# A change to a kernel

A Trainium2 kernel in raw Bass. Each change is traced through the code before it is run; then its result is given, and at the end why.

## The inputs

From the reference program:

~~~python
kernel_name = 'mk_prb_d2_jaxref_r4_91a37f'
~~~

The reference program's inputs, by name, type and shape:

~~~text
L0_attn_x: float32 [1, 4096, 256]
L0_attn_Wq: float32 [1024, 256]
L0_attn_Wk: float32 [1024, 256]
L0_attn_Wv: float32 [1024, 256]
L0_attn_Wo: float32 [256, 1024]
L0_attn_Wg: float32 [16, 256]
L0_attn_Wb: float32 [16, 256]
L0_attn_cq_w: float32 [1024, 1, 4]
L0_attn_cq_b: float32 [1024]
L0_attn_ck_w: float32 [1024, 1, 4]
L0_attn_ck_b: float32 [1024]
L0_attn_cv_w: float32 [1024, 1, 4]
L0_attn_cv_b: float32 [1024]
L0_ffn_router_w: float32 [16, 256]
L0_ffn_router_bias: float32 [16]
L0_ffn_up_proj: float32 [16, 256, 128]
L0_ffn_gate_proj: float32 [16, 256, 128]
L0_ffn_down_proj: float32 [16, 128, 256]
L0_ffn_sh_gate: float32 [256, 256]
L0_ffn_sh_up: float32 [256, 256]
L0_ffn_sh_down: float32 [256, 256]
L1_attn_Wq: float32 [256, 256]
L1_attn_bq: float32 [256]
L1_attn_Wk: float32 [256, 256]
L1_attn_bk: float32 [256]
L1_attn_Wv: float32 [256, 256]
L1_attn_bv: float32 [256]
L1_attn_Wo: float32 [256, 256]
L1_attn_bo: float32 [256]
L1_ffn_router_prob: float32 [4, 512, 4]
L1_ffn_norm_w: float32 [256]
L1_ffn_norm_b: float32 [256]
L1_ffn_q_w: float32 [256, 256]
L1_ffn_q_b: float32 [256]
L1_ffn_k_w: float32 [256, 256]
L1_ffn_k_b: float32 [256]
L1_ffn_v_w: float32 [256, 256]
L1_ffn_v_b: float32 [256]
L1_ffn_o_w: float32 [256, 256]
L1_ffn_o_b: float32 [256]
~~~

## The kernel

This version passes the check below. Parts that the changes do not touch are left out, as marked.

~~~python
from contextlib import ExitStack
import numpy as np
import concourse.bass as bass
from concourse import mybir
F32 = mybir.dt.float32
F16 = mybir.dt.float16
U32 = mybir.dt.uint32
ALU = mybir.AluOpType
ACT = mybir.ActivationFunctionType
AX = mybir.AxisListType
P = 128
T = 4096
# ... lines 13 to 18 left out
NPAIR = H0 * KD // P
C = 64
NCH = T // C
CPB = BLK // C
LEVELS = 6
# ... lines 24 to 37 left out
def shape_constants():
    p = np.arange(P)
    half, s = p // C, p % C
    t = np.arange(C)
    eye = np.eye(P)
    same_head = (half[:, None] == half[None, :]).astype(float)
    running = same_head * (s[:, None] <= s[None, :])
    tri = (s[:, None] <= t[None, :]).astype(float)
    future = np.where(tri > 0, 0.0, -1e30)
    doublings = []
    for n in range(LEVELS):
# ... lines 49 to 58 stand in the diff
    keep = np.zeros((P, KC, EX))
    for e in range(EX):
        for c in range(KC):
            keep[:, c, e] = (c * P + p) < (D >> e)
    parts["keep"] = keep.reshape(P, KC * EX)
    parts.update({
        "ones": np.ones((P, P)),
        "before": (p[:, None] < p[None, :]).astype(float),
        "tile_ends": np.tile(np.arange(NT) * P, (P, 1)).astype(float),
        "experts_up_to": (p[:, None] <= np.arange(NE)[None, :]) * (p[:, None] < NE) * 1.0,
        "slots_before": np.tile((p[:, None] < np.arange(NE)[None, :]) * (p[:, None] < NE) * float(P), (1, NT)),
        "tiles_before": np.repeat((p[:, None] < np.arange(NT)[None, :]) * (p[:, None] < NT) * 1.0, NE, 1),
        "slot_tile": np.tile(np.arange(SLOT_TILES), (P, 1)).astype(float),
# ... lines 72 to 76 left out
    return np.ascontiguousarray(np.concatenate(list(parts.values()), 1).astype(np.float32))
# ... lines 78 to 85 left out
def wait_apart(eng, g, *waits):
    values = [eng.to_reg(value) for _, value in waits]
    eng.wait_ge(g.const_in, 16)
    for (sem, _), value in zip(waits, values):
        eng.wait_ge(sem, value)
def phase_norm_router(nc, g, ctx):
    def sb(name, shape, dt=F32):
        return ctx.enter_context(nc.sbuf_tensor(name, shape, dt))
    def ps(name, shape):
        return ctx.enter_context(nc.psum_tensor(name, shape, F32))
    sems = []
    def sem(name):
        sems.append(ctx.enter_context(nc.semaphore(name)))
        return sems[-1]
# ... lines 100 to 133 left out
    z_gates = sb("z_gates", [P, NCH, 2 * NPAIR])
    log_decay = sb("log_decay", [P, NCH, NPAIR])
    CPT = P // NPAIR
    sums_t = sb("sums_t", [P, NCH // CPT, P])
    z_abs = sb("z_abs", [P, NCH, NPAIR])
    z_exp = sb("z_exp", [P, NCH, NPAIR])
    z_ln = sb("z_ln", [P, NCH, NPAIR])
    b_exp = sb("b_exp", [P, NCH, NPAIR])
# ... lines 142 to 153 left out
        sem(s) for s in ("tile_sum_d", "tile_sum_s", "sum_before_d", "n_tok_d", "n_tok_s", "above_d", "n_tile_d", "n_tile_b_d"))
    last_tile_d, last_tile_s, done_by_d, owner_d, owner_s, slot_mm, picked_d, slot_d, slot_s = (
        sem(s) for s in ("last_tile_d", "last_tile_s", "done_by_d", "owner_d", "owner_s", "slot_mm", "picked_d", "slot_d", "slot_s"))
# ... lines 157 to 161 left out
    def _(sp):
        sp.dma_start(g.const[:], g.const_d[:, 0:EARLY_COLS]).then_inc(g.const_in, 16)
# ... lines 164 to 176 left out
        for q in range(NCH // CPT):
            for h in range(2):
                sp.dma_start(g.sums_d[q * CPT:(q + 1) * CPT, h, :].rearrange("c (n t) -> c n t", t=C),
                             sums_t[:, q, h * C:(h + 1) * C]).then_inc(sums_out, 16)
        sp.wait_ge(rows_out, 16 * NB)
        sp.wait_ge(sums_out, 16 * 2 * (NCH // CPT))
    @block.vector
    def _(dve):
# ... lines 185 to 187 left out
        dve.wait_ge(g.const_in, 16)
# ... lines 189 to 194 left out
        def normalise(i):
# ... lines 196 to 198 left out
            for r in range(G):
                v.tensor_scalar(xn[:, r, :], x_all[:, bass.ds(i * G + r, 1), :].rearrange("p a d -> p (a d)"),
                                mean_var[:, r, 0:1], rstd[:, r:r + 1], ALU.subtract, ALU.mult).then_inc(xn_d, 1)
        def add_bias(i):
            dve.wait_ge(lin_d, i + 1)
            v.tensor_tensor(logits[:], p_logits[:, 0:G * NE].rearrange("p (r e) -> p r e", r=G),
                            spread(router_b[:].unsqueeze(1), [P, G, NE]), ALU.add).then_inc(logit_d, 1)
        def route(i):
# ... lines 207 to 210 left out
            v.tensor_tensor(gap[:], top[:, :, 1], top[:, :, 0], ALU.subtract).then_inc(gap_d, 1)
# ... lines 212 to 216 left out
            v.tensor_scalar(total[:], gap_e[:], 1.0, None, ALU.add).then_inc(wt_d, 1)
# ... lines 218 to 220 left out
            v.tensor_scalar(g.weight[:, bass.ds(i * G, G), 0], share[:], 0.5, None, ALU.mult).then_inc(wt_d, 1)
            dve.wait_ge(wt_d, i * 5 + 4)
            v.tensor_tensor(g.weight[:, bass.ds(i * G, G), 1], g.weight[:, bass.ds(i * G, G), 0], gap_e[:], ALU.mult).then_inc(wt_d, 1)
# ... lines 224 to 237 left out
        v.tensor_tensor(both[:], chosen[0][:], chosen[1][:], ALU.add).then_inc(both_d, 1)
        zg, zb = z_gates[:, :, 0:NPAIR], z_gates[:, :, NPAIR:]
        dve.wait_ge(z_d, NB)
        v.scalar_tensor_tensor(z_abs[:], zg, -1.0, zg, ALU.mult, ALU.max).then_inc(tail_v, 1)
        dve.wait_ge(tail_a, 2)
        v.scalar_tensor_tensor(log_decay[:], zg, 0.0, z_ln[:], ALU.min, ALU.subtract).then_inc(tail_v, 1)
        dve.wait_ge(tail_a, 3)
        v.tensor_scalar(b_exp[:], b_exp[:], 1.0, None, ALU.add).then_inc(tail_v, 1)
        dve.wait_ge(tail_v, 3)
        v.reciprocal(g.beta[:], b_exp[:]).then_inc(tail_v, 1)
        def slots():
# ... lines 249 to 252 left out
            v.tensor_tensor(sum_before[:], late_c("tiles_before")[0:NT, :].rearrange("p (r e) -> p r e", e=NE),
                            spread(tile_sum[:].unsqueeze(1), [NT, NT, NE]), ALU.mult).then_inc(sum_before_d, 1)
# ... lines 255 to 259 left out
            v.tensor_reduce(n_tile[:], above[:], AX.X, ALU.add).then_inc(n_tile_d, 1)
            dve.wait_ge(n_tile_d, 1)
            v.tensor_scalar(n_tile_b[:], late_c("ones")[0:NE, :], n_tile[:], None, ALU.mult).then_inc(n_tile_b_d, 1)
# ... lines 263 to 267 left out
            for k in range(TOPK):
                v.tensor_tensor(picked[k][:], chosen[k][:], p_slot[:].rearrange("p (r e) -> p r e", e=NE), ALU.mult).then_inc(picked_d, 1)
            for k in range(TOPK):
                dve.wait_ge(picked_d, k + 1)
                v.tensor_reduce(slot_f[:, k, :], picked[k][:], AX.X, ALU.add).then_inc(slot_d, 1)
# ... lines 273 to 278 left out
        v.tensor_copy(g.cum[:], p_cum[:].rearrange("p (c n) -> p c n", n=NPAIR)).then_inc(tail_v, 1)
# ... lines 280 to 282 left out
    def _(pool):
        po = nc.gpsimd
        po.memset(g.minus_half[:], -0.5).then_inc(eps_d, 1)
        with looped(nc, pool, NB) as i:
            wait_apart(pool, g, (xn_d, i * G), (mean_d, i * G + G))
            po.tensor_scalar(var_eps[:], mean_var[:, :, 1], EPS, None, ALU.add).then_inc(eps_d, 1)
# ... lines 289 to 294 left out
    def _(act):
        a = nc.scalar
        def stage(i):
# ... lines 298 to 300 left out
            for r in range(G):
                act.wait_ge(xt_d, i * G + (r + 1))
                a.activation(xn_t[:, r], p_xt[r][:, 0:D].rearrange("p (c t) -> p c t", c=KC), ACT.Copy).then_inc(stage_d, 1)
            act.dma_start(g.xn_d[bass.ds(i * BLK, BLK), :].rearrange("(r p) d -> p r d", p=P), xn[:]).then_inc(rows_out, 16)
            act.wait_ge(lin_d, i + 1)
            a.activation(z_gates[:, bass.ds(i * CPB, CPB), :], p_gates[:, 0:CPB * 2 * NPAIR].rearrange("p (c n) -> p c n", c=CPB),
                         ACT.Copy).then_inc(z_d, 1)
        def exponential(i):
            act.wait_ge(gap_d, i + 1)
            a.activation(gap_e[:], gap[:], ACT.Exp).then_inc(gap_e_d, 1)
# ... lines 311 to 316 left out
        a.activation(z_exp[:], z_abs[:], ACT.Exp, scale=-1.0).then_inc(tail_a, 1)
        act.wait_ge(tail_a, 1)
        a.activation(z_ln[:], z_exp[:], ACT.Ln, bias=1.0).then_inc(tail_a, 1)
        a.activation(b_exp[:], z_gates[:, :, NPAIR:], ACT.Exp, scale=-1.0).then_inc(tail_a, 1)
    @block.tensor
    def _(pe):
        te = nc.tensor
        pe.wait_ge(w_in, 48)
        pe.wait_ge(g.const_in, 16)
        def products(i):
# ... lines 327 to 334 left out
            for r in range(G):
# ... lines 336 to 338 left out
                for q in range(P // C):
                    at = (r * (P // C) + q) * 2 * NPAIR
                    for h in range(2):
                        for c in range(KC):
                            last = te.matmul(p_gates[h * C:(h + 1) * C, at:at + 2 * NPAIR], xn_t[:, r, c, q * C:(q + 1) * C],
# ... lines 344 to 372 left out
        for q in range(NCH // CPT):
            last = te.transpose(p_xt[0][:, q * P:(q + 1) * P], g.cum[:, q * CPT:(q + 1) * CPT, :].rearrange("p c n -> p (c n)"), g.c("eye"))
        last.then_inc(rows_d, 1)
def phase_projections(nc, g, ctx):
    def sb(name, shape, dt=F32):
        return ctx.enter_context(nc.sbuf_tensor(name, shape, dt))
    def ps(name):
        return ctx.enter_context(nc.psum_tensor(name, [P, 512], F32))
    sems = []
    def sem(name):
        sems.append(ctx.enter_context(nc.semaphore(name)))
        return sems[-1]
# ... lines 385 to 395 left out
    qkv = sb("qkv", [P, 3, CPB, NPAIR, C])
# ... lines 397 to 400 left out
    conv_in, scaled, cleared, zero_d, slots_out = sem("conv_in"), sem("scaled"), sem("cleared"), sem("zero"), sem("slots_out")
# ... lines 402 to 434 left out
        te = nc.tensor
# ... lines 436 to 451 left out
    def _(act):
# ... lines 453 to 455 left out
        act.wait_ge(scaled, 2)
        def one(b):
            for j in range(PROJ):
# ... lines 459 to 463 left out
                a.activation(raw[:, j % RING, HALO:], p_proj[j % RING][:], ACT.Copy).then_inc(raw_d, 1)
                if SQUARE_AT <= j < NPAIR + SQUARE_AT:
# ... lines 466 to 468 left out
                    a.activation(square[:, k % 2, :].rearrange("p (c t) -> p c t", t=C), qkv[:, KEYS, :, k, :], ACT.Square).then_inc(sq_d, 1)
                if j == INVERT_AT:
# ... lines 471 to 473 left out
                    a.activation(norm[:], norm[:], ACT.Exp, scale=-0.5).then_inc(rec_d, 1)
        blocks(act, one)
    @block.vector
    def _(dve):
        v = nc.vector
        dve.wait_ge(conv_in, 32)
        v.tensor_scalar(conv_w[:, QUERIES], conv_w[:, QUERIES], KD ** -0.5, None, ALU.mult).then_inc(scaled, 1)
        v.tensor_scalar(conv_b[:, QUERIES], conv_b[:, QUERIES], KD ** -0.5, None, ALU.mult).then_inc(scaled, 1)
        dve.wait_ge(scaled, 2)
        def one(b):
            for j in range(PROJ):
# ... lines 485 to 489 left out
                for tap in range(HALO):
# ... lines 491 to 494 left out
                    if tap < HALO - 1:
                        v.scalar_tensor_tensor(rows, cols, w, rows, ALU.mult, ALU.add).then_inc(conv_d, 1)
                    else:
                        chunks = "p (c t) -> p c t"
                        v.scalar_tensor_tensor(qkv[:, n, :, p, :], cols.rearrange(chunks, t=C), w, rows.rearrange(chunks, t=C),
                                               ALU.mult, ALU.add).then_inc(done_d, 1)
# ... lines 501 to 507 left out
    def _(pool):
        po = nc.gpsimd
# ... lines 510 to 512 left out
        def one(b):
            for j in range(PROJ):
# ... lines 515 to 518 left out
                for k in range(2 * (j - INVERT_AT), min(2 * (j - INVERT_AT) + 2, NPAIR)) if j >= INVERT_AT else ():
                    pool.wait_ge(rec_d, b + 1)
                    po.tensor_tensor(qkv[:, KEYS, :, k, :], qkv[:, KEYS, :, k, :], norm[:, k, :].rearrange("p (c t) -> p c t", t=C),
                                     ALU.mult).then_inc(key_d, 1)
        blocks(pool, one)
def phase_delta(nc, g, ctx):
    def sb(name, shape, dt=F32):
        return ctx.enter_context(nc.sbuf_tensor(name, shape, dt))
    def ps(name):
        return ctx.enter_context(nc.psum_tensor(name, [P, NPAIR, C], F32))
    sems = []
    def sem(name):
        sems.append(ctx.enter_context(nc.semaphore("d_" + name)))
        return sems[-1]
    def sem2(name):
        return [sem(f"{name}{x}") for x in range(2)]
    W = [P, NPAIR, C]
    NL = LEVELS - 1
# ... lines 537 to 543 stand in the diff
    rel = sb("rel", [P, 4, NPAIR, C + 1])
    upper = [sb(f"upper{x}", W) for x in range(2)]
    k_g = sb("k_g", [P, 4, NPAIR, C])
# ... lines 547 to 552 stand in the diff
    resid = sb("resid", W)
    u = sb("u", W)
    u_dec = sb("u_dec", W)
    state = sb("state", W)
    state_dec = sb("state_dec", W)
    o_t = sb("o_t", [P, 2, NPAIR, C])
    rows = sb("rows", [P, 2, D])
    place = sb("place", [P, 2, TOPK], U32)
    p_pre = [ps(f"pd_pre{x}") for x in range(2)]
    p_low = [ps(f"pd_low{x}") for x in range(2)]
    p_a, p_b = ps("pd_a"), ps("pd_b")
    loaded = [sem(f"loaded{r}") for r in range(4)]
    rows_in = [sem(f"rows_in{r}") for r in range(2)]
# ... lines 566 to 571 stand in the diff
    diff_d, min_d, grow_d, rel_d, relb_d, qg_d, kg_d = (sem2(s) for s in ("diff", "min", "grow", "rel", "relb", "qg", "kg"))
    kk_d, qk_d, upper_d, att_d, off_d, inv1_d, row_d, rows_d = (sem2(s) for s in ("kk", "qk", "upper", "att", "off", "inv1", "row", "rows"))
    half_d, step_d, lowmm_d, lowc_d, upmm_d, up_d = (sem2(s) for s in ("half", "step", "lowmm", "lowc", "upmm", "up"))
    g.used_sems = sems
    def heads():
        for p in range(NPAIR):
            for h in range(2):
                yield p, slice(h * C, (h + 1) * C)
    def per_pair(t, c):
        return spread(t[:, bass.ds(c, 1), :].rearrange("p a n -> p (a n)").unsqueeze(2), W)
    def over_pairs(ap):
        return spread(ap.unsqueeze(1), W)
    class Couple:
        def __init__(self, eng, c, odd, uses):
            keep = (lambda value: value) if isinstance(c, int) else eng.to_reg
            self.c, self.first = c, isinstance(c, int) and c < 2
            self.now, self.last = keep(c + 1), keep(c)
            self.level = [keep(c * NL + n) for n in range(NL + 1)]
            self.chunk = [c * 2 + x for x in range(2)]
# ... lines 591 to 605 left out
            mid = Couple(engine, i * 2 + 2, 0, i + 2)
            late = Couple(engine, i * 2 + 3, 1, i + 2)
            one(Couple(engine, i * 2 + 1, 1, i + 1), mid, late)
            one(mid, late, Couple(engine, i * 2 + 4, 0, i + 3))
        for it in range(2 * TRIPS + 1, LAST + 1):
            one(fixed(engine, it), fixed(engine, it + 1), fixed(engine, it + 2))
    block = ctx.enter_context(nc.Block())
    @block.sync
    def _(sp):
        sp.dma_start(wo[:], g.given["wo_t"].rearrange("(n p) d -> p n d", p=P)).then_inc(wo_in, 16)
# ... lines 616 to 622 stand in the diff
                sp.dma_start(dst[:, r].rearrange("p n t -> p (n t)"), src).then_inc(loaded[r], 16)
        def load_rows(n):
            if not n.first:
                sp.wait_ge(scattered[n.odd], n.emptied)
            sp.dma_start(rows[:, n.odd, :], g.xn_d[bass.ds(n.c * P, P), :]).then_inc(rows_in[n.odd], 16)
        for x in range(2):
            load(fixed(sp, 0), x)
        load_rows(fixed(sp, 0))
        def one(post, pre, ahead):
            if ahead is None:
                return
# ... lines 634 to 639 stand in the diff
        for r in range(2):
            sp.wait_ge(scattered[r], (LAST + 1) // 2 * 32)
    @block.tensor
    def _(pe):
        te = nc.tensor
        def each(out, lhs, rhs):
            for p, hs in heads():
                last = te.matmul(out[hs, p, :], lhs(p, hs), rhs(p, hs), start=True, stop=True)
            return last
        def eye(p, hs):
            return g.c("eye_c")[hs, :]
        def of(buffer, r=None):
            if r is None:
                return lambda p, hs: buffer[hs, p, :]
            return lambda p, hs: buffer[hs, r, p, :]
        def keys_keys(n, x):
            r = n.ring[x]
            wait_apart(pe, g, (loaded[r], n.loads), (up_d[x], n.level[0]))
            each(p_pre[x], of(k_t, r), of(k_t, r)).then_inc(kk_d[x], 1)
        def keys_queries(n, x):
            r = n.ring[x]
            each(p_low[x], of(k_t, r), of(q_t, r)).then_inc(qk_d[x], 1)
# ... lines 662 to 681 stand in the diff
            each(p_pre[x], of(step[x]), of(inv[x])).then_inc(upmm_d[x], 1)
        def residual(n, x):
            r = n.ring[x]
            wait_apart(pe, g, (kg_d[x], n.now), (ocp_d, n.begun[x]), (state_d, n.ended[x]))
            for p, hs in heads():
                te.matmul(p_a[hs, p, :], v_t[hs, r, p, :], g.c("eye_c")[hs, :], start=True, stop=False)
                last = te.matmul(p_a[hs, p, :], k_g[hs, r, p, :], state[hs, p, :], start=False, stop=True)
            last.then_inc(res_d, 1)
        def updates(n, x):
            wait_apart(pe, g, (tok_d, n.last), (up_d[x], n.level[NL]), (ress_d, n.ended[x]))
            each(p_b, of(inv_fin, n.ring[x]), of(resid)).then_inc(w_d, 1)
        def outputs(n, x):
            r = n.ring[x]
            wait_apart(pe, g, (qg_d[x], n.now), (att_d[x], n.now), (u_d, n.ended[x]))
            for p, hs in heads():
                te.matmul(p_a[hs, p, :], state[hs, p, :], q_t[hs, r, p, :], start=True, stop=False)
                last = te.matmul(p_a[hs, p, :], u[hs, p, :], qk[hs, r, p, :], start=False, stop=True)
            last.then_inc(o_d, 1)
        def new_state(n, x):
            wait_apart(pe, g, (rows_d[x], n.now), (udec_d, n.ended[x]))
            each(p_b, of(k_row, n.ring[x]), of(u_dec)).then_inc(new_d, 1)
        def project(n, pairs):
            out = p_b[:].rearrange("p n t -> p (n t)")
            if pairs[0] == 0:
                wait_apart(pe, g, (wo_in, 16), (state_d, n.stated[1]), (ocp_d, n.ended[1]))
            for p in pairs:
                for x in range(2):
                    last = te.matmul(out[x * C:(x + 1) * C, 0:D], o_t[:, x, p, :], wo[:, p, :], start=p == 0, stop=p == NPAIR - 1)
            if pairs[-1] == NPAIR - 1:
                last.then_inc(proj_d, 1)
        def one(post, pre, ahead):
# ... lines 713 to 715 left out
                residual(post, 0)
            if pre is not None:
                keys_keys(pre, 1)
                keys_queries(pre, 0)
                key_rows(pre, 0)
            if post is not None:
                updates(post, 0)
            if pre is not None:
                keys_queries(pre, 1)
                key_rows(pre, 1)
# ... lines 726 to 737 stand in the diff
            for k in range(1, NL):
                if pre is not None:
                    for x in range(2):
                        low(pre, x, k)
                        up(pre, x, k)
                    half(pre, 0, k + 1)
                if post is not None and k <= 3:
                    (updates, outputs, new_state)[k - 1](post, 1)
                if pre is not None:
                    half(pre, 1, k + 1)
            if post is not None:
                project(post, range(0, NPAIR // 2))
            if pre is not None:
                up(pre, 0, NL)
            if post is not None:
# ... lines 753 to 758 stand in the diff
        a = nc.scalar
        act.wait_ge(cleared, 2)
        def grown(n, x):
            r = n.ring[x]
            if not n.first:
                act.wait_ge(sdec_d, n.older[x])
# ... lines 765 to 771 stand in the diff
                act.wait_ge(att_d[x], n.before)
                act.wait_ge(relb_d[x], n.before)
                act.wait_ge(udec_d, n.older[x])
            act.wait_ge(min_d[x], n.now)
            a.activation(rel[:, r, :, 1:], diff[x][:], ACT.Exp).then_inc(rel_d[x], 1)
        def keep_residual(n, x):
            act.wait_ge(res_d, n.ended[x])
            a.activation(resid[:], p_a[:], ACT.Copy).then_inc(ress_d, 1)
        def keep_rows(n, x):
            if not n.first:
                act.wait_ge(new_d, n.older[x])
            act.wait_ge(row_d[x], n.now)
            a.activation(k_row[:, n.ring[x]], p_pre[x][:], ACT.Copy).then_inc(rows_d[x], 1)
        def keep_outputs(n, x):
# ... lines 786 to 794 stand in the diff
            if pre is not None:
                keep_rows(pre, 0)
# ... lines 797 to 813 stand in the diff
                    related(ahead, x)
            if post is not None:
                act.wait_ge(proj_d, post.now)
                a.activation(g.attn_tok[:, bass.ds(post.c, 1), :].rearrange("p a d -> p (a d)"),
                             p_b[:].rearrange("p n t -> p (n t)")[:, 0:D], ACT.Copy).then_inc(tok_d, 1)
        for x in range(2):
            grown(fixed(act, 0), x)
            related(fixed(act, 0), x)
        couples(act, one)
    @block.vector
# ... lines 824 to 835 stand in the diff
                dve.wait_ge(res_d, n.older[x])
            dve.wait_ge(grow_d[x], n.now)
# ... lines 838 to 843 stand in the diff
            r = n.ring[x]
            if not n.first:
                dve.wait_ge(o_d, n.older[x])
            dve.wait_ge(rel_d[x], n.now)
            dve.wait_ge(qk_d[x], n.now)
            v.tensor_tensor(qk[:, r], p_low[x][:], rel[:, r, :, 1:], ALU.mult).then_inc(att_d[x], 1)
        def take_updates(n, x):
            dve.wait_ge(udec_d, n.begun[x])
            dve.wait_ge(w_d, n.ended[x])
            v.tensor_tensor(u[:], p_b[:], per_pair(g.beta, n.chunk[x]), ALU.mult).then_inc(u_d, 1)
        def take_state(n, x):
            dve.wait_ge(sdec_d, n.ended[x])
            dve.wait_ge(new_d, n.ended[x])
            v.tensor_tensor(state[:], state_dec[:], p_b[:], ALU.add).then_inc(state_d, 1)
# ... lines 858 to 863 stand in the diff
            else:
                dve.wait_ge(up_d[x], n.level[k - 1])
            if k == NL and not n.first:
                dve.wait_ge(w_d, n.older[x])
            dve.wait_ge(upmm_d[x], n.level[k])
            v.tensor_tensor(inv[x][:] if k < NL else inv_fin[:, n.ring[x]], inv[x][:], p_pre[x][:], ALU.add).then_inc(up_d[x], 1)
        def one(post, pre, ahead):
            if pre is not None:
                take_upper(pre, 0)
                take_upper(pre, 1)
                attention(pre, 0)
            if post is not None:
                take_updates(post, 0)
            if pre is not None:
                attention(pre, 1)
            if post is not None:
                take_state(post, 0)
            if pre is not None:
                mask_step(pre, 0, 1)
                mask_step(pre, 1, 1)
# ... lines 884 to 889 stand in the diff
                    mask_step(pre, 0, k + 1)
                if post is not None and k in (1, 3):
                    (take_updates if k == 1 else take_state)(post, 1)
                if pre is not None:
                    mask_step(pre, 1, k + 1)
            if ahead is not None:
                decays(ahead, 1)
            if pre is not None:
                for x in range(2):
                    add_up(pre, x, NL)
        for x in range(2):
            decays(fixed(dve, 0), x)
        couples(dve, one)
    @block.gpsimd
    def _(pool):
        po = nc.gpsimd
# ... lines 906 to 911 stand in the diff
        def scale_rel(n, x):
            pool.wait_ge(half_d[x], n.level[0])
            pool.wait_ge(rel_d[x], n.now)
            po.tensor_tensor(upper[x][:], rel[:, n.ring[x], :, 0:C], per_pair(g.beta, n.chunk[x]), ALU.mult).then_inc(relb_d[x], 1)
        def first_inverse(n, x):
            pool.wait_ge(up_d[x], n.level[0])
            pool.wait_ge(upper_d[x], n.now)
# ... lines 919 to 924 stand in the diff
        def grow_queries(n, x):
            r = n.ring[x]
            pool.wait_ge(grow_d[x], n.now)
            pool.wait_ge(qk_d[x], n.now)
            po.tensor_tensor(q_t[:, r], q_t[:, r], grow[:, r, :, 1:], ALU.mult).then_inc(qg_d[x], 1)
        def scatter(n):
            if not n.first:
                pool.wait_ge(scattered[n.odd], n.emptied)
            po.tensor_copy(place[:, n.odd, :], g.slot[:, bass.ds(n.c, 1), :].rearrange("p a k -> p (a k)")).then_inc(place_d, 1)
            wait_apart(pool, g, (place_d, n.now), (rows_in[n.odd], n.filled))
            for k in range(TOPK):
                po.indirect_dma_start(g.slots_d[:, :], bass.IndirectOffsetOnAxis(ap=place[:, n.odd, k:k + 1], axis=0),
                                      rows[:, n.odd, :], None).then_inc(scattered[n.odd], 16)
        def one(post, pre, ahead):
# ... lines 939 to 948 stand in the diff
            if post is not None:
                decay_state(post, 1)
                decay_updates(post, 1)
                scatter(post)
            if ahead is not None:
                for x in range(2):
                    scale_rel(ahead, x)
        for x in range(2):
            scale_rel(fixed(pool, 0), x)
        couples(pool, one)
def phase_experts(nc, g, ctx):
    def sb(name, shape, dt=F32):
        return ctx.enter_context(nc.sbuf_tensor(name, shape, dt))
    sems = []
    def sem(name):
        sems.append(ctx.enter_context(nc.semaphore("e_" + name)))
        return sems[-1]
# ... lines 966 to 986 left out
        sem(n) for n in ("xt", "xtc", "gu", "tanh", "silu", "glu", "ht", "htc", "dn", "y"))
# ... lines 988 to 993 left out
    def _(sp):
# ... lines 995 to 1001 left out
        for c in range(KC):
            for half, w in ((slice(0, HID), "gate_p"), (slice(HID, 2 * HID), "up_w")):
                pieces.append((gate_up[:, c, :, half], g.given[w][:, c * P:(c + 1) * P, :].rearrange("e p h -> p e h")))
# ... lines 1005 to 1017 left out
        te = nc.tensor
# ... lines 1019 to 1077 left out
    def _(act):
# ... lines 1079 to 1086 left out
        def one(x, gu, h, dn):
            if x is not None:
# ... lines 1089 to 1091 left out
                a.activation(x_t[:, x % 2], p_x[x % 2][:, 0:D].rearrange("p (c t) -> p c t", c=KC), ACT.Copy).then_inc(xtc_d, 1)
# ... lines 1093 to 1097 left out
            if dn is not None:
# ... lines 1099 to 1101 left out
                a.activation(y[:, dn % RING, :], p_y[dn % 2][:, 0:D], ACT.Copy).then_inc(y_d, 1)
        staged(one)
    @block.vector
    def _(dve):
        v = nc.vector
        def shared_glu(n):
# ... lines 1108 to 1111 left out
            v.scalar_tensor_tensor(sh_act[:, u, :], sh_act[:, u, :], 1.0, p_gate[u][:], ALU.add, ALU.mult).then_inc(ssilu_d, 1)
            dve.wait_ge(ssilu_d, n + 1)
            v.tensor_tensor(sh_hid[:, b % 2, u, :], sh_act[:, u, :], p_up[u][:], ALU.mult).then_inc(sglu_d, 1)
        def shared_add(b):
            for q in range(2):
                dve.wait_ge(sout_d, b * 2 + q + 1)
                kept = g.attn_tok[:, b * SUB + 2 * q:b * SUB + 2 * q + 2, :]
                v.scalar_tensor_tensor(kept, p_out[q][:].rearrange("p (s d) -> p s d", s=2), 0.5, kept, ALU.mult, ALU.add).then_inc(sadd_d, 1)
# ... lines 1120 to 1126 left out
        def one(x, gu, h, dn):
            if gu is not None:
                act_n = act_h[:, gu % 2, :]
                dve.wait_ge(tanh_d, gu + 1)
                v.scalar_tensor_tensor(act_n, act_n, 1.0, p_gu[gu % 2][:, 0:HID], ALU.add, ALU.mult).then_inc(silu_d, 1)
# ... lines 1132 to 1134 left out
                v.tensor_tensor(hidden[:, gu % 2, :], act_n, p_gu[gu % 2][:, HID:2 * HID], ALU.mult).then_inc(glu_d, 1)
# ... lines 1136 to 1141 left out
def phase_second_norm(nc, g, ctx):
    def sb(name, shape, dt=F32):
        return ctx.enter_context(nc.sbuf_tensor(name, shape, dt))
    def ps(name):
        return ctx.enter_context(nc.psum_tensor(name, [P, 512], F32))
    sems = []
    def sem(name):
        sems.append(ctx.enter_context(nc.semaphore("s_" + name)))
        return sems[-1]
# ... lines 1151 to 1190 left out
    half_d, routed_d, x1_d, st1_d, mv1_d, ve1_d, rs1_d, xn1_d, st2_d, mv2_d, ve2_d, rs2_d, z_d = (
        sem(n) for n in ("half", "routed", "x1", "st1", "mv1", "ve1", "rs1", "xn1", "st2", "mv2", "ve2", "rs2", "z"))
    xnt_d, xns_d, zt_d, zs_d, kv_d, q_d, qk_d, v_d = (sem(n) for n in ("xnt", "xns", "zt", "zs", "kv", "q", "qk", "v"))
    kpre_d, vone_d, kmin_d, kexp_d, kf_d, sum_d, acc_d, qmin_d, qmax_d, qexp_d, qf_d = (
        sem(n) for n in ("kpre", "vone", "kmin", "kexp", "kf", "sum", "acc", "qmin", "qmax", "qexp", "qf"))
# ... lines 1196 to 1220 left out
    def _(sp):
# ... lines 1222 to 1230 left out
        def load(n):
            sp.wait_ge(half_d, n.free)
# ... lines 1233 to 1253 left out
    def _(pool):
        po = nc.gpsimd
# ... lines 1256 to 1266 left out
        def root(a, n, mv_d, ve_d, rs_d, used_d):
            r = a.r
            wait_apart(pool, g, (used_d, a.free), (mv_d, a.t + 1))
            po.tensor_scalar(var_eps[:, r, n:n + 1], mean_var[:, r, n, 1:2], EPS, None, ALU.add).then_inc(ve_d, 1)
            pool.wait_ge(ve_d, a.t + 1)
            po.tensor_tensor(rstd[:, r, n:n + 1], var_eps[:, r, n:n + 1], g.minus_half[:], ALU.pow).then_inc(rs_d, 1)
        def add_base(a):
            pool.wait_ge(base_out[a.r], a.uses * 16)
            pool.wait_ge(xn1_d, a.t + 1)
            po.tensor_tensor(base[:, a.r, :], x1[:, a.r, :], xn1[:, a.r, :], ALU.add).then_inc(base_d, 1)
        def query_features(c):
# ... lines 1278 to 1280 left out
            po.tensor_tensor(q_feat[:, c.r], q_max[:, c.r], q_min[:, c.r], ALU.add).then_inc(qf_d, 1)
        def remainders(d):
            pool.wait_ge(lo_d, d.free)
            pool.wait_ge(hi_d, d.t + 1)
            po.tensor_tensor(qk_rest[:, d.r], qk_f[:, d.r], qk_parts[:, d.r, 0], ALU.subtract).then_inc(rest_d, 1)
# ... lines 1286 to 1299 left out
    def _(pe):
        te = nc.tensor
# ... lines 1302 to 1341 left out
        def sums(d):
# ... lines 1343 to 1348 left out
        def one(ahead, a, b, c, d):
            if d is not None:
                sums(d)
# ... lines 1352 to 1360 left out
    def _(act):
        a_ = nc.scalar
        act.wait_ge(ready, READY)
        def key_exp(n):
            act.wait_ge(kmin_d, n.t + 1)
            a_.activation(k_min[:, n.r, :], k_min[:, n.r, :], ACT.Exp).then_inc(kexp_d, 1)
        def query_exp(n):
            act.wait_ge(qmin_d, n.t * KC + KC)
            a_.activation(q_min[:, n.r], q_min[:, n.r], ACT.Exp).then_inc(qexp_d, 1)
        def keep_turned(b):
# ... lines 1371 to 1373 left out
            a_.activation(xn1_t[:, r], p_xn[:, 0:D].rearrange("p (c t) -> p c t", c=KC), ACT.Copy).then_inc(xns_d, 1)
# ... lines 1375 to 1379 left out
        def high(n):
# ... lines 1381 to 1388 left out
            a_.activation(qk_parts[:, r, 0], qk_f[:, r], ACT.Copy).then_inc(hi_d, 1)
        def low(d):
            act.wait_ge(rest_d, d.t + 1)
            a_.activation(qk_parts[:, d.r, 1], qk_rest[:, d.r], ACT.Copy).then_inc(lo_d, 1)
# ... lines 1393 to 1405 left out
    def _(dve):
# ... lines 1407 to 1410 left out
        for n in range(2):
            for c in range(KC):
                for e in range(EX):
                    v.tensor_scalar(norm_t[:, n, c, e * TILES:(e + 1) * TILES], spread(keep[:, c, e:e + 1], [P, TILES]),
                                    norm_wb[:, c, n:n + 1], None, ALU.mult).then_inc(ready, 1)
        v.tensor_scalar(qk_b[:], qk_b[:], QK_SCALE, None, ALU.mult).then_inc(ready, 1)
        v.memset(g.kv_sum[:], 0.0).then_inc(acc_d, 1)
        def residual(a):
# ... lines 1419 to 1421 left out
            v.tensor_tensor(x1[:, r, :], x_in[:, r, :], g.attn_tok[:, bass.ds(t, 1), :].rearrange("p a d -> p (a d)"), ALU.add).then_inc(half_d, 1)
            dve.wait_ge(routed_in[r], a.uses * 32 + 32)
            for k, (done, ready) in enumerate(((half_d, routed_d), (routed_d, x1_d))):
                dve.wait_ge(done, t + 1)
                v.scalar_tensor_tensor(x1[:, r, :], share[:, r, k, :], g.weight[:, bass.ds(t, 1), k], x1[:, r, :], ALU.mult, ALU.add).then_inc(ready, 1)
# ... lines 1427 to 1430 left out
        def normed(a):
# ... lines 1432 to 1434 left out
            v.tensor_scalar(xn1[:, r, :], x1[:, r, :], mean_var[:, r, 0, 0:1], rstd[:, r, 0:1], ALU.subtract, ALU.mult).then_inc(xn1_d, 1)
# ... lines 1436 to 1439 left out
        def nested(a):
# ... lines 1441 to 1443 left out
            v.tensor_scalar(z[:, r, :], xn1[:, r, :], mean_var[:, r, 1, 0:1], rstd[:, r, 1:2], ALU.subtract, ALU.mult).then_inc(z_d, 1)
        def keys_values(n):
# ... lines 1446 to 1449 left out
            v.tensor_tensor(k_pre[:, r, :], p_kv[:, 0:D], kv_b[:, 0:D], ALU.add).then_inc(kpre_d, 1)
            v.tensor_tensor(v_ones[:, r, :, 0:P], p_kv[:, D:].rearrange("p (c t) -> p c t", c=KC),
                            kv_b[:, D:].rearrange("p (c t) -> p c t", c=KC), ALU.add).then_inc(vone_d, 1)
            dve.wait_ge(kpre_d, t + 1)
            v.tensor_scalar(k_min[:, r, :], k_pre[:, r, :], 0.0, None, ALU.min).then_inc(kmin_d, 1)
        def queries(n):
# ... lines 1456 to 1458 left out
            for c in range(KC):
                v.tensor_scalar(q_min[:, r, c, :], p_q[:, c * P:(c + 1) * P], q_b[:, c:c + 1], 0.0, ALU.add, ALU.min).then_inc(qmin_d, 1)
                v.tensor_scalar(q_max[:, r, c, :], p_q[:, c * P:(c + 1) * P], q_b[:, c:c + 1], 0.0, ALU.add, ALU.max).then_inc(qmax_d, 1)
            dve.wait_ge(kexp_d, t + 1)
            v.scalar_tensor_tensor(k_feat[:, r, :], k_pre[:, r, :], 0.0, k_min[:, r, :], ALU.max, ALU.add).then_inc(kf_d, 1)
        def values(n):
            t = n.t
            dve.wait_ge(v_d, t + 1)
            v.tensor_tensor(g.v_one[:, bass.ds(t, 1), :, 0:3:2, :].rearrange("p a n h d -> p (a n) h d"),
                            p_v[:, 0:D].rearrange("p (n h d) -> p n h d", h=2, d=DF), v_b[:].rearrange("p (n h d) -> p n h d", h=2, d=DF),
                            ALU.add).then_inc(vout_d, 1)
        def sums(d):
# ... lines 1471 to 1473 left out
            v.tensor_tensor(g.kv_sum[:].rearrange("p c n -> p (c n)"), g.kv_sum[:].rearrange("p c n -> p (c n)"),
                            p_sum[:, 0:KC * (P + 1)], ALU.add).then_inc(acc_d, 1)
        def one(ahead, a, b, c, d):
            if a is not None:
                residual(a)
            if d is not None:
                sums(d)
# ... lines 1481 to 1491 left out
def phase_attention(nc, g, ctx):
    def sb(name, shape, dt=F32):
        return ctx.enter_context(nc.sbuf_tensor(name, shape, dt))
    sems = []
    def sem(name):
        sems.append(ctx.enter_context(nc.semaphore("a_" + name)))
        return sems[-1]
# ... lines 1499 to 1550 left out
        sem(n) for n in ("s", "exp", "pv", "mm", "red", "max", "neg", "row", "rowc"))
    o_d, num_d, inv_d, attn_d = sem("o"), sem("num"), sem("inv"), sem("attn")
    lq_in, base_in, dens_d, dene_d, denr_d, nums_d, lin_d, fin_d, bb_d, out_d, out_out = (
        sem(n) for n in ("lq_in", "base_in", "dens", "dene", "denr", "nums", "lin", "fin", "bb", "out", "out_out"))
# ... lines 1555 to 1607 left out
    def _(pool):
        po = nc.gpsimd
# ... lines 1610 to 1616 left out
        for b in range(NB):
            e = b * EX // NB
            m = D >> e
            for c in range(KC):
                po.tensor_scalar(nest_ob[:, c, b, 0:m], nest_o[:, c, 0:m], keep[:, c, e:e + 1], None, ALU.mult).then_inc(ready, 1)
            po.tensor_tensor(bias_b[:, b, 0:m], bias[:, 0:m], nest_b[:, 0:m], ALU.add).then_inc(ready, 1)
            if m < D:
                po.tensor_copy(bias_b[:, b, m:], bias[:, m:]).then_inc(ready, 1)
        for c in range(KC):
            po.tensor_tensor(kv_block[:, c, :], g.kv_sum[:, c, 0:P], g.c("head_block"), ALU.mult).then_inc(ready, 1)
            po.tensor_scalar(ks_block[:, c, :], g.c("head_block"), g.kv_sum[:, c, P:], None, ALU.mult).then_inc(ready, 1)
        pool.wait_ge(ready, READY)
        def normalise(n, p):
            for hh in range(2):
# ... lines 1631 to 1634 left out
                po.tensor_tensor(attn[at:at + DF, c, :], o_num[DEN[hh], :], o_inv[DEN[hh], :], ALU.mult).then_inc(attn_d, 1)
        def one(b, before):
            for p in range(HP):
                if p == 0:
# ... lines 1639 to 1642 left out
                    po.tensor_tensor(base[:], base[:], spread(bias_b[:, bass.ds(b, 1), :], [P, SUB, D]), ALU.add).then_inc(bb_d, 1)
# ... lines 1644 to 1651 left out
        te = nc.tensor
# ... lines 1653 to 1754 left out
    def _(act):
        a = nc.scalar
        def copy_rows(n, p):
            act.wait_ge(row_d, n + 1)
            for hh in range(2):
                a.activation(queries[ROW:KR, p, hh, :], p_f[ROW_AT[hh]:ROW_AT[hh] + 1, :], ACT.Copy).then_inc(rowc_d, 1)
        copy_rows(0, 0)
        def take_nums(n):
            act.wait_ge(attn_d, n * 2)
            act.wait_ge(o_d, n + 1)
            for hh in range(2):
                a.activation(o_num[DEN[hh], :], o_raw[NUM[hh], :], ACT.Copy).then_inc(num_d, 1)
        def one(b, before):
            for p in range(HP):
                n = b * HP + p
                for j in range(NKT):
                    act.wait_ge(pv_d, n * NKT + (j - 1) if before is not None or p > 0 or j > 0 else 0)
                    act.wait_ge(s_d, n * NKT + (j + 1))
                    a.activation(prob[:, j % 2], p_s[j % 2][:], ACT.Exp, scale=SCORE_SCALE).then_inc(exp_d, 1)
# ... lines 1774 to 1782 left out
    def _(dve):
# ... lines 1784 to 1788 left out
        def max_end(n):
# ... lines 1790 to 1793 left out
            v.tensor_scalar(neg_max[:], row_max[:], -1.0 / MAX_ROW, None, ALU.mult).then_inc(neg_d, 1)
# ... lines 1795 to 1801 left out
        def add_base(b, s):
# ... lines 1803 to 1806 left out
            v.tensor_tensor(out[:, s, :], p_f[:, 0:D], base[:, s, :], ALU.add).then_inc(out_d, 1)
# ... lines 1808 to 1812 left out
        def one(b, before):
            for p in range(HP):
# ... lines 1815 to 1821 left out
                for j in range(NKT):
# ... lines 1823 to 1832 left out
                    if p == 1 and j - 1 in DENS_AT:
# ... lines 1834 to 1837 left out
                        v.tensor_scalar(den[:, c, :], p_f[:], 1e-6, None, ALU.add).then_inc(dene_d, 1)
# ... lines 1839 to 1843 left out
                    if p == 3 and j - 1 in NUMS_AT:
# ... lines 1845 to 1849 left out
                        v.tensor_tensor(lin[:, c, :], p_f[:], den[:, c, :], ALU.mult).then_inc(lin_d, 1)
        blocks(dve, one)
        last = NB * HP - 1
# ... lines 1853 to 1866 left out
def build(nc, shapes):
# ... lines 1868 to 1871 left out
    g.chunks_d = {n: nc.dram_tensor(f"{n}_d", (NCH, P, NPAIR * C), F32, kind="Internal").ap() for n in "kqv"}
    g.sums_d = nc.dram_tensor("sums_d", (NCH, 2, NPAIR * C), F32, kind="Internal").ap()
# ... lines 1874 to 1879 left out
    with ExitStack() as whole:
        def sb(name, shape, dt=F32):
            return whole.enter_context(nc.sbuf_tensor(name, shape, dt))
# ... lines 1883 to 1887 left out
        g.beta = sb("beta", [P, NCH, NPAIR])
        g.cum = sb("cum", [P, NCH, NPAIR])
# ... lines 1890 to 1894 left out
        g.const_in = whole.enter_context(nc.semaphore("const_in"))
        rows = "(c p) n -> p c n"
        with ExitStack() as until_sum:
            def sb3(name, shape):
                return until_sum.enter_context(nc.sbuf_tensor(name, shape, F32))
# ... lines 1900 to 1964 left out
~~~

## The check

Each version is built for the chip and then run in the instruction-level simulator with its race detector on. The run must end, and the outputs must be finite and agree with the reference within bounds. A version can fail by a data race, a semaphore race, a deadlock, NaN or inf, wrong values, a read of memory that it has not written, or a refusal by the build. The simulator fills memory that was never written with NaN and refuses most reads of bytes that still belong to an earlier tile.

## Change 1, to the kernel above

~~~diff
--- before.py
+++ after.py
@@ -49,10 +49,12 @@
         w = 1 << n
         doublings.append((s[:, None] // (2 * w) == t[None, :] // (2 * w)) * (s[:, None] % (2 * w) >= w) * (t[None, :] % (2 * w) < w) * -1.0)
     couples = (s[:, None] // 2 == t[None, :] // 2) * (s[:, None] % 2 < 1) * (t[None, :] % 2 >= 1) * 1.0
+    couples_low = (s[:, None] // 2 == t[None, :] // 2) * (s[:, None] % 2 >= 1) * (t[None, :] % 2 < 1) * -1.0
     eye_c = (s[:, None] == t[None, :]).astype(float)
     parts = {
         "eye": eye, "same_head": same_head, "running": running, "future": future,
         "couples": couples, "doublings": np.concatenate(doublings[1:], 1), "eye_c": eye_c,
+        "couples_low": couples_low, "previous": (p[:, None] == p[None, :] - 1).astype(float),
         "iota": np.tile(np.arange(NE), (P, 1)).astype(float),
         "head_block": (p[:, None] // DL == p[None, :] // DL).astype(float),
     }
@@ -537,7 +539,8 @@
     LOADS = 5
     LAST = NCH // 2 - 1
     TRIPS = (LAST - 3) // 2
-    k_t, q_t, v_t, sums = (sb(n, [P, 4, NPAIR, C]) for n in ("k_t", "q_t", "v_t", "sums"))
+    k_t, q_t, v_t = (sb(n, [P, 4, NPAIR, C]) for n in ("k_t", "q_t", "v_t"))
+    sums = sb("sums", [P, 2, NPAIR, C])
     wo = sb("wo", [P, NPAIR, D])
     diff = [sb(f"diff{x}", W) for x in range(2)]
     grow = sb("grow", [P, 4, NPAIR, C + 1])
@@ -547,6 +550,8 @@
     qk = sb("qk", [P, 4, NPAIR, C])
     inv = [sb(f"inv{x}", W) for x in range(2)]
     inv_low = [sb(f"inv_low{x}", W) for x in range(2)]
+    low_1 = [sb(f"low_1{x}", W) for x in range(2)]
+    beta_before = sb("beta_before", [P, NCH, NPAIR])
     step = [sb(f"step{x}", W) for x in range(2)]
     inv_fin = sb("inv_fin", [P, 4, NPAIR, C])
     k_row = sb("k_row", [P, 4, NPAIR, C])
@@ -566,6 +571,8 @@
     scattered = [sem(f"scattered{r}") for r in range(2)]
     place_d = sem("place")
     wo_in, cleared = sem("wo_in"), sem("cleared")
+    shifted_d, beta_d = sem("shifted"), sem("beta")
+    pairs_d, scaled_d = sem2("pairs"), sem2("scaled")
     res_d, ress_d, w_d, u_d, udec_d, o_d, ocp_d = (sem(s) for s in ("res", "ress", "w", "u", "udec", "o", "ocp"))
     new_d, sdec_d, state_d = (sem(s) for s in ("new", "sdec", "state"))
     proj_d, tok_d = sem("proj"), sem("tok")
@@ -616,7 +623,7 @@
         def load(n, x):
             r, m = n.ring[x], n.chunk[x]
             for h in range(2):
-                sp.dma_start(sums[h * C:(h + 1) * C, r].rearrange("p n t -> p (n t)"),
+                sp.dma_start(sums[h * C:(h + 1) * C, x].rearrange("p n t -> p (n t)"),
                              spread(g.sums_d[bass.ds(m, 1), h, :], [C, NPAIR * C])).then_inc(loaded[r], 16)
             for name, dst in (("k", k_t), ("q", q_t), ("v", v_t)):
                 src = g.chunks_d[name][bass.ds(m, 1)].rearrange("a p n -> p (a n)")
@@ -634,6 +641,9 @@
             for x in range(2):
                 if post is not None:
                     sp.wait_ge(o_d, post.ended[x])
+                if pre is not None:
+                    sp.wait_ge(diff_d[x], pre.now)
+                    sp.wait_ge(grow_d[x], pre.now)
                 load(ahead, x)
             load_rows(ahead)
         couples(sp, one)
@@ -662,20 +672,19 @@
         def key_rows(n, x):
             wait_apart(pe, g, (upper_d[x], n.now))
             each(p_pre[x], of(k_t, n.ring[x]), eye).then_inc(row_d[x], 1)
-        def first_low(n, x):
-            wait_apart(pe, g, (att_d[x], n.now), (inv1_d[x], n.now))
-            for p, hs in heads():
-                last = te.matmul(p_low[x][hs, p, :], inv[x][hs, p, :], g.c("eye_c")[hs, :], start=p == 0, stop=False, skip_group_check=True)
-            last.then_inc(lowmm_d[x], 1)
         def half(n, x, k):
             freed = (rows_d[x], n.now) if k == 1 else (up_d[x], n.level[k - 1])
             wait_apart(pe, g, freed, (lowc_d[x], n.level[k]))
-            each(p_pre[x], of(upper[x]), of(inv_low[x])).then_inc(half_d[x], 1)
+            each(p_pre[x], of(upper[x]), of(low_1[x] if k == 1 else inv_low[x])).then_inc(half_d[x], 1)
         def low(n, x, k):
-            wait_apart(pe, g, (step_d[x], n.level[k]))
+            if k == 1:
+                wait_apart(pe, g, (inv1_d[x], n.now), (step_d[x], n.level[k]))
+            else:
+                wait_apart(pe, g, (step_d[x], n.level[k]))
             for p, hs in heads():
-                last = te.matmul(p_low[x][hs, p, :], inv[x][hs, p, :], step[x][hs, p, :], start=False, stop=k == NL - 1, skip_group_check=True)
-            last.then_inc(lowmm_d[x], 1)
+                last = te.matmul(p_low[x][hs, p, :], inv[x][hs, p, :], step[x][hs, p, :], start=k == 1 and p == 0, stop=k == NL - 1,
+                                 skip_group_check=True)
+            last.then_inc(lowmm_d[x], 2 if k == 1 else 1)
         def up(n, x, k):
             if k == NL:
                 wait_apart(pe, g, (step_d[x], n.level[k]))
@@ -726,12 +735,10 @@
             if post is not None:
                 outputs(post, 0)
             if pre is not None:
-                first_low(pre, 0)
+                half(pre, 0, 1)
             if post is not None:
                 new_state(post, 0)
             if pre is not None:
-                first_low(pre, 1)
-                half(pre, 0, 1)
                 half(pre, 1, 1)
             if post is not None:
                 residual(post, 1)
@@ -753,6 +760,9 @@
                 project(post, range(NPAIR // 2, NPAIR))
             if pre is not None:
                 up(pre, 1, NL)
+        pe.wait_ge(g.const_in, 16)
+        te.matmul(p_a[:].rearrange("p n t -> p (n t)"), g.c("previous"), g.beta[:].rearrange("p c n -> p (c n)"), start=True, stop=True).then_inc(shifted_d, 1)
+        pe.wait_ge(beta_d, 1)
         couples(pe, one)
     @block.scalar
     def _(act):
@@ -765,7 +775,7 @@
                 act.wait_ge(kg_d[x], n.before)
                 act.wait_ge(qg_d[x], n.before)
             act.wait_ge(loaded[r], n.loads)
-            a.activation(grow[:, r, :, 1:], sums[:, r], ACT.Exp).then_inc(grow_d[x], 1)
+            a.activation(grow[:, r, :, 1:], sums[:, x], ACT.Exp).then_inc(grow_d[x], 1)
         def related(n, x):
             r = n.ring[x]
             if not n.first:
@@ -786,9 +796,6 @@
             act.wait_ge(proj_d, n.last)
             act.wait_ge(o_d, n.ended[x])
             a.activation(o_t[:, x], p_a[:], ACT.Copy).then_inc(ocp_d, 1)
-        def keep_low(n, x, k):
-            act.wait_ge(lowmm_d[x], n.level[k + 1])
-            a.activation(inv_low[x][:], p_low[x][:], ACT.Copy).then_inc(lowc_d[x], 1)
         def one(post, pre, ahead):
             if post is not None:
                 keep_residual(post, 0)
@@ -797,17 +804,9 @@
                 keep_rows(pre, 1)
             if post is not None:
                 keep_outputs(post, 0)
-            if pre is not None:
-                keep_low(pre, 0, 0)
-                keep_low(pre, 1, 0)
             if post is not None:
                 keep_residual(post, 1)
-            for k in range(1, NL):
-                if pre is not None:
-                    for x in range(2):
-                        keep_low(pre, x, k)
-                if post is not None and k == 2:
-                    keep_outputs(post, 1)
+                keep_outputs(post, 1)
             if ahead is not None:
                 for x in range(2):
                     grown(ahead, x)
@@ -824,12 +823,14 @@
     def _(dve):
         v = nc.vector
         v.memset(state[:], 0.0).then_inc(state_d, 1)
+        dve.wait_ge(shifted_d, 1)
+        v.tensor_copy(beta_before[:], p_a[:].rearrange("p n t -> p (n t)").rearrange("p (c n) -> p c n", n=NPAIR)).then_inc(beta_d, 1)
         masks = g.c("doublings").rearrange("p (n t) -> p n t", n=NL)
         def decays(n, x):
             r = n.ring[x]
             dve.wait_ge(rel_d[x], n.last)
             dve.wait_ge(loaded[r], n.loads)
-            v.tensor_tensor(diff[x][:], sums[:, r], per_pair(g.cum, n.chunk[x]), ALU.subtract).then_inc(diff_d[x], 1)
+            v.tensor_tensor(diff[x][:], sums[:, x], per_pair(g.cum, n.chunk[x]), ALU.subtract).then_inc(diff_d[x], 1)
             dve.wait_ge(diff_d[x], n.now)
             v.tensor_tensor(diff[x][:], diff[x][:], over_pairs(g.c("future")), ALU.min).then_inc(min_d[x], 1)
             if not n.first:
@@ -838,6 +839,7 @@
             v.scalar_tensor_tensor(k_g[:, r], k_t[:, r], -1.0, grow[:, r, :, 0:C], ALU.mult, ALU.mult).then_inc(kg_d[x], 1)
         def take_upper(n, x):
             dve.wait_ge(kk_d[x], n.now)
+            v.tensor_tensor(low_1[x][:], p_pre[x][:], over_pairs(g.c("couples_low")), ALU.mult).then_inc(pairs_d[x], 1)
             dve.wait_ge(relb_d[x], n.now)
             v.tensor_tensor(upper[x][:], p_pre[x][:], upper[x][:], ALU.mult).then_inc(upper_d[x], 1)
         def attention(n, x):
@@ -858,6 +860,9 @@
         def mask_step(n, x, k):
             dve.wait_ge(half_d[x], n.level[k])
             v.tensor_tensor(step[x][:], p_pre[x][:], over_pairs(masks[:, k - 1, :]), ALU.mult).then_inc(step_d[x], 1)
+        def add_low(n, x, k):
+            dve.wait_ge(lowmm_d[x], n.level[k + 1])
+            v.tensor_tensor(inv_low[x][:], low_1[x][:], p_low[x][:], ALU.add).then_inc(lowc_d[x], 1)
         def add_up(n, x, k):
             if k == 1:
                 dve.wait_ge(inv1_d[x], n.now)
@@ -884,6 +889,7 @@
             for k in range(1, NL):
                 if pre is not None:
                     for x in range(2):
+                        add_low(pre, x, k)
                         add_up(pre, x, k)
                     if k == NL - 1 and ahead is not None:
                         decays(ahead, 0)
@@ -906,6 +912,7 @@
         po.memset(grow[:], 1.0).then_inc(cleared, 1)
         po.memset(rel[:], 0.0).then_inc(cleared, 1)
         pool.wait_ge(cleared, 2)
+        pool.wait_ge(beta_d, 1)
         def decay_state(n, x):
             pool.wait_ge(state_d, n.ended[x])
             po.tensor_tensor(state_dec[:], state[:], spread(grow[:, n.ring[x], :, C:C + 1], W), ALU.mult).then_inc(sdec_d, 1)
@@ -919,6 +926,11 @@
             po.tensor_tensor(inv[x][:], upper[x][:], over_pairs(g.c("couples")), ALU.mult).then_inc(off_d[x], 1)
             pool.wait_ge(off_d[x], n.now)
             po.tensor_tensor(inv[x][:], over_pairs(g.c("eye_c")), inv[x][:], ALU.subtract).then_inc(inv1_d[x], 1)
+        def first_low(n, x):
+            pool.wait_ge(pairs_d[x], n.now)
+            po.tensor_tensor(low_1[x][:], low_1[x][:], per_pair(beta_before, n.chunk[x]), ALU.mult).then_inc(scaled_d[x], 1)
+            pool.wait_ge(scaled_d[x], n.now)
+            po.tensor_tensor(low_1[x][:], over_pairs(g.c("eye_c")), low_1[x][:], ALU.add).then_inc(lowc_d[x], 1)
         def decay_updates(n, x):
             pool.wait_ge(u_d, n.ended[x])
             po.tensor_tensor(u_dec[:], u[:], spread(rel[:, n.ring[x], :, C:C + 1], W), ALU.mult).then_inc(udec_d, 1)
@@ -939,10 +951,13 @@
             if post is not None:
                 decay_state(post, 0)
             if pre is not None:
+                first_low(pre, 0)
+                first_low(pre, 1)
+            if post is not None:
+                decay_updates(post, 0)
+            if pre is not None:
                 first_inverse(pre, 0)
                 first_inverse(pre, 1)
-            if post is not None:
-                decay_updates(post, 0)
             if pre is not None:
                 grow_queries(pre, 0)
                 grow_queries(pre, 1)
~~~

### Trace

**1. Hunks in order.**
- Constants: `couples_low` (64 columns) and `previous` (128 columns) added.
- `sums` shrinks from 4 slots to 2.
- New buffers `low_1[x]` and `beta_before`; new semaphores `shifted_d`, `beta_d`, `pairs_d`, `scaled_d`.
- SP: `load` writes `sums[:, x]`; added waits on `diff_d[x]` and `grow_d[x]`.
- PE: `first_low` removed; `half` at k=1 reads `low_1`; `low` at k=1 starts the group in `p_low` and increments by 2; `half(pre, 0, 1)` moves ahead of `new_state`; a shifting matmul goes into `p_a`.
- ACT: `keep_low` removed, `keep_outputs(post, 1)` earlier, `grown` reads `sums[:, x]`.
- DVE: copy into `beta_before`; `low_1` product in `take_upper`; `add_low`.
- Pool: wait on `beta_d`; new `first_low`; `decay_updates(post, 0)` before `first_inverse`.

**2. Is the new first factor right?** The old one was the transpose of `eye_c - upper*couples`. `scale_rel` uses `rel[..., 0:C]`, shifted by one column, so upper[s,t] = KK[s,t]·exp(sum[t-1]-cum[s])·beta[s]. At s=2m, t=2m+1 the exponent is cum[2m]-cum[2m], giving factor 1. The transpose at (2m+1, 2m) is -KK·beta[2m]. The new code takes KK (symmetric) times `couples_low` (-1 at odd s, even t), times `beta_before`, plus `eye_c`. A matmul gives `lhsT.T @ rhs`; `previous[p, j]` is 1 at p=j-1, so row j receives beta[j-1]. For s=2m+1 that is beta[2m]. Row 64 receives the other half's row 63, but s=0 is even and masked; row 0 gets 0. Values agree.

**3. Shapes and setup.** `g.beta` flattens to NCH·NPAIR = 64·NPAIR columns; `p_a` to NPAIR·64. Equal. The matmul has `start=True`. DVE waits `shifted_d` 1, copies, raises `beta_d`; PE waits `beta_d` 1 before reusing `p_a`, and Pool before its loop. DVE reads PSUM and writes SBUF, which is legal. DVE's earlier memset waits for nothing, so no startup cycle. The offset table and `EARLY_COLS` are left out; whether they are derived from `parts` is not decided here.

**4. Can a load overwrite `sums[:, x]` too early?** For ahead couple 1, pre is 0. Readers of slot x are `decays(0, x)` and `grown(0, x)`; SP waits for `diff_d[x]` ≥ 1 and `grow_d[x]` ≥ 1. Those increments sit on exactly the reading instructions. A middle couple, pre=10, waits for 11, one increment per couple. At the end `ahead is None` returns. The later `min` reads `diff`, not `sums`. Readers still wait `loaded[r]` with 5 DMAs per slot, r unchanged. Closed.

**5. Does that wait close a cycle?** `decays(pre)` and `grown(pre)` ran in the preceding iteration or prologue. DVE reaches `decays(ahead, 0)` at k=4, and needs `grow_d` from ACT. ACT first passes `keep_outputs(post, 1)`, which needs `outputs(post, 1)`, issued at PE's k=2 after DVE's `take_updates` at k=1. All earlier. No cycle.

**6. Semaphore numbers.** NL=5. `lowmm_d` per couple: 2+1+1+1 = 5. `add_low` waits `level[k + 1]`: for couple 0, 2, 3, 4, 5; for couple 10, 52 to 55. `lowc_d`: one from Pool, four from DVE, 5 in all; `half` waits 1 to 5.

Could Pool's and DVE's increments of `lowc_d` trade places? Pool's for couple c follows `pairs_d`, raised by DVE after couple c-1's `add_low`. DVE's first for c follows `lowmm_d`, from `low(1)`, behind `step_d`, behind `half_d`, whose matmul waited for Pool's increment. Ordered both ways.

**7. Is an increment of 2 legal on a matmul?** The Trainium skill's overview page says compute semaphores increment by 1, beside 16 for DMA. The helper takes a count, and the other printed engine increments are all 1. Whether that sentence is a refusal or merely the usual amount cannot be settled from the printed lines. Arithmetically 2 is right, and no wait needs the intermediate value. This stays a risk.

**8. `p_low` reuse.** `first_low` used to wait `att_d`; that wait is gone. `low(1)` waits `step_d`, whose `mask_step(pre, x, 1)` follows `attention(pre, x)` on DVE. The Trainium skill's Vector page describes an engine whose next operation does not start until the pipe empties. The page warns that this is no data-visibility fence, but here the older access is a PSUM read, and a read has ended by then. Ordered. The same holds for `key_rows`, waiting on `upper_d` with the added `low_1` read of `p_pre` in front of it.

Later levels: `low(k+1)` needs `step_d`, from `half(k+1)`, which waited for `lowc_d` of `add_low(k)`. DVE's read and PE's next write in the bank do not overlap. The next couple's `keys_queries` follows `up_d` `level[0]`, downstream of `half(5)` and `lowc_d` 5.

**9. Flags.** `start=k == 1 and p == 0` fires for both halves at p=0, clearing the bits over quadrants 0-1 and 2-3; p≥1 finds clear bits and overwrites; k≥2 accumulates. The old qk data is replaced. The sum at level k is `low_1` plus the products of levels 1..k, equal to the old accumulation. `k == 1` also waits `inv1_d`, so `inv` is written.

**10. `low_1` lifetime.** DVE writes it (`pairs_d`), Pool multiplies (`scaled_d`, waited), Pool adds (`lowc_d`). PE waits `lowc_d`; DVE's `add_low` is behind it through `half_d` and `lowmm_d`. The next write needs `kk_d`, behind `up_d` of all five levels, and follows `add_low(4)` on DVE. `inv_low` is overwritten at level k after `low(k)`, itself issued after `half(k)` on in-order PE. Closed.

**11. Queue order.** PE's `half(pre, 0, 1)` needs `rows_d[0]` and Pool's `first_low`. Pool waits only on `pairs_d`, from DVE's `take_upper`, before any wait on `w_d`. PE's `updates(post, 0)` is already issued, so `take_updates`, `decay_updates` and `new_state(post, 0)` follow. `take_state(post, 0)` precedes DVE's `mask_step`; its `new_d` needs nothing later. At k=1 DVE's `add_low(1, 1)` needs `low(1, 1)`, issued before `half(0, 2)`. `take_updates(post, 1)` comes after `mask_step(0, 2)`, while PE's `updates(post, 1)` comes after `half(0, 2)`. No circle.

**12. ACT without `keep_low`.** Did its waits protect other buffers? `grown` waits `sdec_d`, `kg_d`, `qg_d`; `related` waits `att_d`, `relb_d`, `udec_d`, `min_d`; `keep_outputs` waits `proj_d` and `o_d`. Each is explicit, for the older user or, as `min_d` and `o_d`, for the current producer, so these three depended on none of the removed waits.

**13. Space.** `sums` gives back 2·NPAIR·256 bytes, `low_1` takes the same; `beta_before` adds 256·NPAIR and constants 768 bytes. Growth is small; the total cannot be formed.

**14. Weighing.** No race, cycle or wrong value was found. The riskiest access is `low(1)` over `p_low`, closed by `wait_apart(pe, g, (inv1_d[x], n.now), (step_d[x], n.level[k]))` together with DVE order. Remaining doubts are the increment of 2, the unseen constant table and SBUF room, all build matters. The forecast is a pass.

Verdict before the run: it passes the check (chance of passing: 77 in 100).

### Result

The version passed the check. It also gave the right result on a Trainium2 chip.

## Why change 1 passed

A near version failed with a data race:

~~~text
RaceCondition: Single-core race (core 0)
READ(inv0) without proper synchronization with prior op WRITE(inv0) which is Pool instruction #496, but this READ is only synchronized with Pool instructions through #495.
Prior Instruction I-9942 :  PL TensorTensor wait:S[d_upper0]>=1 out=[dt.float32@inv0_set:[[512, 128], [1, 512]]] in=[dt.float32@upper0_set:[[512, 128], [1, 512]], dt.float32@const_set+448:[[1240, 128], [0, 8], [1, 64]]] op=AluOpType.mult  update:S[d_off0]++1
[cut]
~~~

From that version to this one:

~~~diff
--- before.py
+++ after.py
@@ -678,5 +678,8 @@
             each(p_pre[x], of(upper[x]), of(low_1[x] if k == 1 else inv_low[x])).then_inc(half_d[x], 1)
         def low(n, x, k):
-            wait_apart(pe, g, (step_d[x], n.level[k]))
+            if k == 1:
+                wait_apart(pe, g, (inv1_d[x], n.now), (step_d[x], n.level[k]))
+            else:
+                wait_apart(pe, g, (step_d[x], n.level[k]))
             for p, hs in heads():
                 last = te.matmul(p_low[x][hs, p, :], inv[x][hs, p, :], step[x][hs, p, :], start=k == 1 and p == 0, stop=k == NL - 1,
~~~

The easiest place to break is PE's read of `inv[x]` in `low` at k = 1. Before the change, `first_low` on PE waited `(inv1_d[x], n.now)`, and later `low` calls were issued behind it. The change removes that wait with the function.

The other wait, `step_d[x]`, does not replace it. It leads back through `mask_step`, `half_d` and `half(pre, x, 1)` to `lowc_d`, which Pool now raises in its own `first_low`. Pool issues that before `first_inverse`, which writes `inv[x]`. So `step_d` can be met while `inv[x]` is unwritten or half made. The added `wait_apart(pe, g, (inv1_d[x], n.now), (step_d[x], n.level[k]))` restores the order.

The near version differs only there. Its message gives a READ of `inv0` against Pool instruction #496, I-9942, the `couples` multiply that raises `d_off0`, with the reader synchronized only through #495. The reader is not printed; likely it is the `low` matmul, since DVE's `add_up` at k = 1 waits `inv1_d[x]` itself. The rule, a read with no drain or barrier between it and its producer needs a wait that covers the producer's last write, comes from the message and the code.

The passing version also ran right on the chip; the near version on a chip is not run.

The trace in hindsight. The forecast was right. Step 9 decided it: "`k == 1` also waits `inv1_d`, so `inv` is written". Step 14 quotes the same line but ties it to `p_low`; what its `inv1_d` part guards is `inv[x]`.

Step 11 is false in "Pool waits only on `pairs_d`": `decay_state(post, 0)` first waits `state_d`, and `first_low` also waits `scaled_d`. Both are met by earlier work, so no circle follows.

Step 8 is false in "whose next operation does not start until the pipe empties": the Trainium skill's VectorE page adds that an operation that is not held starts earlier. The read's end was thus inferred.

The pass settles step 7's increment of 2, the constants left open in step 3 and the space left open in step 13; these rested on left-out lines or a guess.

To carry over. When a change moves the making of one operand to another engine and deletes the function that waited for a second operand, check that the first remaining reader of the second operand still waits for its last write. Follow each remaining semaphore back to see whether its chain passes that write.
